# A change to a kernel

A Trainium2 kernel in Tile. Each change is traced through the code before it is run; then its result is given, and at the end why.

## The inputs

The reference program's inputs, by name, type and shape:

~~~text
x: float32 [3125, 256]
src: int32 [53125]
dst: int32 [53125]
edge_type_16: int32 [53125]
edge_weight: float32 [53125]
L0_gnn_thetas: float32 [3, 256, 256]
L0_gnn_phis: float32 [3, 256, 256]
L0_gnn_gammas: float32 [3, 256]
L0_gnn_betas: float32 [3, 256]
L1_gnn_basis1: float32 [8, 256, 256]
L1_gnn_att1: float32 [16, 8]
L1_gnn_root1: float32 [256, 256]
L1_gnn_bias1: float32 [256]
L1_gnn_ln1_g: float32 [256]
L1_gnn_ln1_b: float32 [256]
L1_gnn_basis2: float32 [8, 256, 256]
L1_gnn_att2: float32 [16, 8]
L1_gnn_root2: float32 [256, 256]
L1_gnn_bias2: float32 [256]
L1_gnn_ln2_g: float32 [256]
L1_gnn_ln2_b: float32 [256]
L2_gnn_W: float32 [256, 256]
L2_gnn_b: float32 [256]
L3_gnn_Wqkv: float32 [256, 768]
L3_gnn_bqkv: float32 [768]
L3_gnn_ln_attn_g: float32 [256]
L3_gnn_ln_attn_b: float32 [256]
L3_gnn_ln_res_g: float32 [256]
L3_gnn_ln_res_b: float32 [256]
L3_gnn_W_in: float32 [256, 1024]
L3_gnn_b_in: float32 [1024]
L3_gnn_W_out: float32 [1024, 256]
L3_gnn_b_out: float32 [256]
~~~

## The kernel

This version passes the check below. Parts that the changes do not touch are left out, as marked.

~~~python
from contextlib import ExitStack
import numpy as np
import concourse.bass as bass
import concourse.tile as tile
from concourse import mybir
from concourse._compat import with_exitstack
F32 = mybir.dt.float32
BF = mybir.dt.bfloat16
I32 = mybir.dt.int32
AF = mybir.ActivationFunctionType
OP = mybir.AluOpType
AX = mybir.AxisListType
PSUM = bass.MemoryType.PSUM
DRAM = bass.MemoryType.DRAM
N = 3125
E = 53125
D = 256
T = 25
KS = [42, 24, 22, 21, 20, 20, 19, 18, 18, 17, 17, 17, 16, 16, 15, 15, 14, 14, 14, 13, 13, 12, 11, 10, 9]
NRS = [128] * 24 + [53]
SO = [sum(KS[:j]) for j in range(T)]
# ... lines 22 to 25 left out
KP = [k + 1 for k in KS]
# ... lines 27 to 41 left out
    if (KP[_j], NRS[_j]) not in MOFF:
# ... lines 43 to 48 left out
        kp, o, w = KP[j], MOFF[(KP[j], NRS[j])], WID[j]
# ... lines 50 to 58 left out
def bc(t, free, off=0, parts=None):
    a = t if isinstance(t, bass.AP) else t[:]
    p = list(a.ap[0])
    if parts is not None:
        p = [p[0], parts]
    return bass.AP(tensor=a.tensor, offset=a.offset + off, ap=[p] + [list(f) for f in free])
class Kern:
    def __init__(self, tc, ins, out, stop=None):
        self.tc, self.nc, self.i, self.out, self.stop = tc, tc.nc, ins, out, stop
        self.done = False
    def gather(self, out, table, idx, axis=0):
        self.nc.gpsimd.indirect_dma_start(
            out=out, out_offset=None, in_=table,
            in_offset=bass.IndirectOffsetOnAxis(ap=idx, axis=axis))
# ... lines 73 to 81 left out
        self.pos = self.cst.tile([128, S], I32, name="pos_nm")
        self.mask = self.cst.tile([128, S], F32, name="mask_nm")
# ... lines 84 to 91 left out
        self.x1t = self.dr.tile([T * 128, 256], F32, name="x1t")
        self.h1t = self.dr.tile([T * 128, 256], F32, name="h1t")
        self.yt = self.dr.tile([T * 128, 256], F32, name="yt")
        self.qvt = self.dr.tile([T * 128, 512], F32, name="qvt")
        self.kt = self.dr.tile([T * 128, 256], F32, name="kt")
        self.fl = [self.dr.tile([3, 128 * KP[j]], F32, name=f"fl{j}") for j in range(T)]
        self.xpc = ExitStack()
        xpp = self.xpc.enter_context(tc.tile_pool(name="xpp", bufs=1, side="right"))
        self.xp = [xpp.tile([128, D], F32, name=f"xp{j}") for j in range(T)]
# ... lines 101 to 125 left out
        with tc.tile_pool(name="fin", bufs=1) as fp, tc.tile_pool(name="finp", bufs=1, space=PSUM) as fpp:
# ... lines 127 to 135 left out
    def dump(self, tiles, key):
        if self.stop != key:
            return False
        for j in range(T):
            nr = NRS[j]
            self.scatter(tiles[j][:nr], j)
        self.done = True
        return True
    def scatter(self, src, j):
        nr = NRS[j]
        self.nc.gpsimd.indirect_dma_start(
            out=self.out, out_offset=bass.IndirectOffsetOnAxis(ap=self.nperm[:nr, j:j + 1], axis=0),
            in_=src, in_offset=None)
# ... lines 149 to 152 left out
        self.ident = cst.tile([128, 128], F32, name="ident")
# ... lines 154 to 162 left out
        self.ones = cst.tile([128, 128], F32, name="ones")
# ... lines 164 to 169 left out
        self.iop = cst.tile([128, 1], F32, name="iop")
        nc.gpsimd.iota(self.iop, pattern=[[0, 1]], base=0, channel_multiplier=1,
                       allow_small_or_imprecise_dtypes=True)
# ... lines 173 to 180 left out
        wp = ctx.enter_context(tc.tile_pool(name="w0", bufs=1))
        self.w0 = [wp.tile([128, 2, 512], F32, name=f"w0_{l}") for l in range(3)]
# ... lines 183 to 187 left out
        with tc.tile_pool(name="w0l", bufs=2) as lp, tc.tile_pool(name="w0p", bufs=2, space=PSUM) as pp:
# ... lines 189 to 200 left out
    def pre(self, ctx):
        nc, tc = self.nc, self.tc
        p = ctx.enter_context(tc.tile_pool(name="pre", bufs=1))
        pp = ctx.enter_context(tc.tile_pool(name="prep", bufs=2, space=PSUM))
# ... lines 205 to 234 left out
        zt = p.tile([1, PADF * 3], F32, name="zt")
# ... lines 236 to 242 left out
            tp = p2.tile([128, 2, 128], F32, name="tp")
# ... lines 244 to 256 left out
            pq = p2.tile([128, 256], F32, name="pq")
# ... lines 258 to 269 left out
        ep = pp.tile([128, T], F32, name="ep", tag="sm")
        nc.tensor.matmul(ep, self.uincl, cnt, start=True, stop=False)
        nc.tensor.matmul(ep, self.ones, cum, start=False, stop=True)
# ... lines 273 to 287 left out
        nc.vector.tensor_tensor(oh, bc(pay, [[5, T], [0, 64]], off=2), bc(self.iocb, [[0, T], [1, 64]]), OP.is_equal)
# ... lines 289 to 298 left out
        bp = pp.tile([128, 64], F32, name="bp", tag="sm")
        nc.tensor.matmul(bp, self.ustr, rr, start=True, stop=False)
        nc.tensor.matmul(bp, tb, self.ltstr, start=False, stop=True)
# ... lines 302 to 335 left out
        nc.vector.tensor_copy(self.key, ip_s[:, 2])
        t0 = self.tabs[0]
# ... lines 338 to 353 stand in the diff
            nc.vector.scalar_tensor_tensor(kc, self.key, 3.0, self.kcb, OP.mult, OP.add)
            nc.vector.tensor_scalar(f[:, T:2 * T], kc, float(3 * PADF), None, OP.is_gt)
            with tc.tile_pool(name="chk", bufs=1) as cp:
# ... lines 357 to 387 left out
                ps = tp_.tile([128, 2, 128], F32, name="tp")
# ... lines 389 to 392 left out
        def fetch(j):
            K, nr = KS[j], NRS[j]
            blk = bp.tile([128, KS[0] + 1, 3], F32, name="blk")
            tot = (2 * PADF + E) * 3
            w = (K + 1) * 3
            view = self.etab[0:tot // w * w].rearrange("(a b) -> a b", b=w)
            self.gather(blk[:nr, :K + 1].rearrange("p a b -> p (a b)"), view, self.idxb[:nr, j:j + 1], axis=1)
            m = self.mask[:nr, SO[j]:SO[j] + K]
            nc.vector.tensor_scalar(m, self.ioc[:nr, :K], self.key[:nr, j:j + 1], float(K + 1), OP.add, OP.is_ge)
            d = bp.tile([128, KS[0]], F32, name="dsel")
# ... lines 403 to 431 stand in the diff
                et = ep.tile([16, 1024], F32, name="et16")
# ... lines 433 to 447 stand in the diff
            if l == 0:
                fetch(0)
# ... lines 450 to 473 stand in the diff
                        nc.vector.tensor_tensor(acc[:nr, :g], prev[:nr, :g, :256], t[:nr, :g, :256], OP.max)
                        if g < 4:
# ... lines 476 to 504 stand in the diff
            sc = st.tile([128, 2, 2], F32, name=f"sc{l}")
            ve = st.tile([128, 2], F32, name=f"ve{l}")
# ... lines 507 to 510 left out
            nc.vector.tensor_tensor(ve, mv[:, :, 0], sc[:, 0], OP.mult)
            nc.vector.tensor_tensor(sc[:, 1], self.bet[:, l], ve, OP.subtract)
            for c0 in range(0, N, 512):
# ... lines 514 to 551 stand in the diff
        mv = pool.tile([128, 2], F32, name="ln_mv", bufs=4)
        rs = pool.tile([128, 1], F32, name="ln_rs", bufs=4)
        nc.vector.bn_stats(st[:nr], u)
# ... lines 555 to 560 stand in the diff
        nc = self.nc
# ... lines 562 to 568 stand in the diff
        return t
    def L1(self, ctx):
        nc, tc = self.nc, self.tc
        wp = ctx.enter_context(tc.tile_pool(name="l1w", bufs=1))
        em = wp.tile([128, MTOT], F32, name="emask")
        nc.scalar.dma_start(em, self.i["emask"])
        basis, root, bias, lg, lb = [], [], [], [], []
        for li in (1, 2):
# ... lines 577 to 589 left out
        w2 = wp.tile([128, 2, 256], F32, name="w2")
        nc.scalar.dma_start(w2, self.i["L2_gnn_W"].rearrange("(k p) o -> p k o", p=128))
        rc = wp.tile([128, T], F32, name="rc")
        nc.vector.tensor_scalar(rc, self.key, 1.0, None, OP.add)
        self.dinv = self.cst.tile([128, T], F32, name="dinv")
# ... lines 595 to 605 stand in the diff
                K, kp, nr, nch, wd = KS[j], KP[j], NRS[j], NCH[j], WID[j]
                mv = wk.tile([128, mvw], F32, name="mv")
                o = MOFF[(kp, nr)]
                nc.vector.tensor_tensor(
                    mv[:, :nch * wd * 8].rearrange("p (c w b) -> p c w b", c=nch, w=wd),
                    bc(em, [[wd, nch], [1, wd], [0, 8]], off=o),
                    bc(self.coef, [[16, nch], [0, wd], [1, 8]], off=CO[j] * 16 + li * 8), OP.mult)
                halves = [(0, min(nr, 64))] + ([(64, nr)] if nr > 64 else [])
                zt = [zp_.tile([128, 2, 512], F32, name="z") for _ in halves]
# ... lines 615 to 624 stand in the diff
                    n0, n1 = WIN[j][c]
                    for q, (a, b) in enumerate(halves):
# ... lines 627 to 629 left out
                        for h in range(2):
                            off = (c * wd + s0 - n0) * 8
                            nc.tensor.matmul(zt[q][:, h, (s0 - a) * 8:(s1 - a) * 8], g[:, h * 128:(h + 1) * 128],
                                             mv[:, off:off + (s1 - s0) * 8],
# ... lines 634 to 674 stand in the diff
        wq = wp.tile([128, 2, 768], F32, name="wq")
        nc.scalar.dma_start(wq, self.i["L3_gnn_Wqkv"].rearrange("(k p) o -> p k o", p=128))
        bq = wp.tile([1, 768], F32, name="bq")
        nc.scalar.dma_start(bq, self.i["L3_gnn_bqkv"].rearrange("(a b) -> a b", a=1))
        b2 = self.bcl(wp, "b2", self.i["L2_gnn_b"])
        ag = self.bcl(wp, "ag", self.i["L3_gnn_ln_attn_g"])
        ab = self.bcl(wp, "ab", self.i["L3_gnn_ln_attn_b"])
# ... lines 682 to 687 left out
        bi = wp.tile([128, 8], F32, name="bi")
        with nc.allow_non_contiguous_dma(reason="small"):
# ... lines 690 to 702 stand in the diff
                    g = gp.tile([128, 4, 256], F32, name="g2")
                    for k in range(min(4, K - k0)):
# ... lines 705 to 799 stand in the diff
        NT = 25
        big = ctx.enter_context(tc.tile_pool(name="sb", bufs=1))
# ... lines 802 to 809 left out
        xs = big.tile([P, NT, 256], F32, name="s_x")
        nc.sync.dma_start(xs, self.i["x"].rearrange("(t p) d -> p t d", p=P))
        dr = ctx.enter_context(tc.tile_pool(name="sdr", bufs=1, space=DRAM))
        tab = dr.tile([N, 256], F32, name="s_tab")
        htab = dr.tile([N, 4096], F32, name="s_h")
        qvt = dr.tile([N, 768], F32, name="s_qkv")
        scd = dr.tile([E, 8], F32, name="s_sc")
        mtd = dr.tile([N, 8], F32, name="s_m")
        ps2 = ctx.enter_context(tc.tile_pool(name="sps", bufs=2, space=PSUM))
        sm = ctx.enter_context(tc.tile_pool(name="ssm", bufs=2))
        dinv = big.tile([P, NT], F32, name="s_dinv")
# ... lines 821 to 826 left out
        def segsum(acc, width, build):
            with tc.tile_pool(name="sgg", bufs=2) as g, tc.tile_pool(name="sg1", bufs=1) as g1:
# ... lines 829 to 844 left out
        with tc.tile_pool(name="sl0", bufs=1) as b0:
            with ExitStack() as c1:
# ... lines 847 to 853 left out
                for l in range(3):
# ... lines 855 to 887 left out
                    for k in range(2):
                        nc.scalar.activation(hT[:, k], aT[:, k], AF.Relu, bias=sc[:, 1, k:k + 1], scale=sc[:, 0, k:k + 1])
            for t in range(NT):
                tp = ps2.tile([128, 2, 128], F32, name="s_tp")
# ... lines 892 to 898 stand in the diff
        with tc.tile_pool(name="sl1", bufs=1) as b1:
            nc.vector.tensor_copy(hs, xs)
            for li in (1, 2):
                with tc.tile_pool(name="sl1w", bufs=1) as bw, tc.tile_pool(name="sl1k", bufs=1) as bk:
# ... lines 903 to 927 left out
                with tc.tile_pool(name="sl1p", bufs=1) as bw, tc.tile_pool(name="sl1q", bufs=2) as bk:
# ... lines 929 to 937 left out
                    for t in range(NT):
# ... lines 939 to 945 left out
                        nc.vector.tensor_tensor(o15, o15, acc[:, t, :256], OP.add)
                        nc.vector.tensor_scalar(o15, o15, cnt[:, t:t + 1], None, OP.mult)
# ... lines 948 to 960 stand in the diff
            w2 = bw.tile([128, 2, 256], F32, name="s_w2")
            nc.sync.dma_start(w2, self.i["L2_gnn_W"].rearrange("(k p) o -> p k o", p=128))
# ... lines 963 to 972 left out
            for t in range(NT):
                u = bk.tile([P, 256], F32, name="s_u")
# ... lines 975 to 981 stand in the diff
            bq = self.bcl(bw, "s_bq", self.i["L3_gnn_bqkv"])
            ag = self.bcl(bw, "s_ag", self.i["L3_gnn_ln_attn_g"])
# ... lines 984 to 990 stand in the diff
                trn(h, ht)
                qk = bk.tile([P, 768], F32, name="s_qk")
# ... lines 993 to 1011 left out
            with tc.tile_pool(name="s_m1", bufs=1) as mp:
# ... lines 1013 to 1045 left out
        with tc.tile_pool(name="sl4", bufs=1) as bw, tc.tile_pool(name="sl4k", bufs=2) as bk:
# ... lines 1047 to 1056 left out
            for t in range(NT):
                rs = bk.tile([P, 8], F32, name="s_rs")
                nc.vector.tensor_scalar(rs, acc[:, t, 256:], 1e-30, None, OP.max)
                nc.vector.reciprocal(rs, rs)
                xx = bk.tile([P, 256], F32, name="s_xx")
                nc.vector.tensor_tensor(xx.rearrange("p (h d) -> p h d", d=32), acc[:, t, :256].rearrange("p (h d) -> p h d", d=32),
# ... lines 1063 to 1069 stand in the diff
                nc.vector.tensor_tensor(xx, xx, bo[:P], OP.add)
                yt = bk.tile([128, 2, P], F32, name="s_yt")
                trn(y, yt)
                gt = bk.tile([128, 8, P], F32, name="s_gt")
                for f in range(8):
                    ps = ps2.tile([128, 512], F32, name="s_ps")
                    for k in range(2):
                        nc.tensor.matmul(ps[:, :P], win[:, k, f * 128:(f + 1) * 128], yt[:, k], start=(k == 0), stop=(k == 1))
                    nc.scalar.activation(gt[:, f], ps[:, :P], AF.Gelu, bias=bi[:, f:f + 1])
                ps = ps2.tile([128, 512], F32, name="s_ps")
# ... lines 1080 to 1086 stand in the diff
_INS = ['x', 'src', 'dst', 'edge_type_16', 'edge_weight', 'L0_gnn_thetas', 'L0_gnn_phis', 'L0_gnn_gammas',
        'L0_gnn_betas', 'L1_gnn_basis1', 'L1_gnn_att1', 'L1_gnn_root1', 'L1_gnn_bias1', 'L1_gnn_ln1_g', 'L1_gnn_ln1_b',
# ... lines 1089 to 1105 left out
~~~

## The check

Each version is built for the chip and then run in the instruction-level simulator with its race detector on. The run must end, and the outputs must be finite and agree with the reference within bounds. A version can fail by a data race, a semaphore race, a deadlock, NaN or inf, wrong values, a read of memory that it has not written, or a refusal by the build. The simulator fills memory that was never written with NaN and refuses most reads of bytes that still belong to an earlier tile. Tile gives a tile its slot at its first write; tiles of one tag take their slots in the order in which the code first writes them, while other ready work may be reordered; a deadlock over slots is found when the kernel is built.

## Change 1, to the kernel above

~~~diff
--- before.py
+++ after.py
@@ -338,16 +338,36 @@
         nc.sync.dma_start(t0[:1536].rearrange("(c p) d -> p c d", p=128), pt[:, :12])
         nc.scalar.dma_start(t0[1536:3072].rearrange("(c p) d -> p c d", p=128), pt[:, 12:24])
         nc.scalar.dma_start(t0[3072:3125], pt[:53, 24])
+    def spawn(self, gen):
+        self.pend.append(gen)
+    def tick(self, n=1):
+        for _ in range(n):
+            for g in list(self.pend):
+                try:
+                    next(g)
+                except StopIteration:
+                    self.pend.remove(g)
+    def drain(self):
+        while self.pend:
+            self.tick()
     def L0(self, ctx):
         nc, tc = self.nc, self.tc
         bp = ctx.enter_context(tc.tile_pool(name="l0b", bufs=3))
-        gp = ctx.enter_context(tc.tile_pool(name="l0g", bufs=12))
+        gp = ctx.enter_context(tc.tile_pool(name="l0g", bufs=9))
         wk = ctx.enter_context(tc.tile_pool(name="l0w", bufs=2))
         st = ctx.enter_context(tc.tile_pool(name="l0s", bufs=1))
         pq_ = ctx.enter_context(tc.tile_pool(name="l0pq", bufs=2, space=PSUM))
         tp_ = ctx.enter_context(tc.tile_pool(name="l0tp", bufs=2, space=PSUM))
         pp_ = ctx.enter_context(tc.tile_pool(name="l0pp", bufs=3, space=PSUM))
-        blks, sels = {}, {}
+        ep = ctx.enter_context(tc.tile_pool(name="emp", bufs=2))
+        eps_ = ctx.enter_context(tc.tile_pool(name="emps", bufs=1, space=PSUM))
+        self.pend = []
+        blks, sels, fls = {}, {}, {}
+        att = st.tile([16, 16], F32, name="att")
+        nc.scalar.dma_start(att[:, :8], self.i["L1_gnn_att1"])
+        nc.scalar.dma_start(att[:, 8:], self.i["L1_gnn_att2"])
+        is15 = st.tile([16, 1], F32, name="is15")
+        nc.vector.tensor_scalar(is15, self.iop[:16], 15.0, None, OP.is_equal)
         def checks():
             f = self.flg
             kc = st.tile([128, T], F32, name="kc")
@@ -403,29 +423,38 @@
             sel = bp.tile([128, KS[0]], I32, name="sel")
             nc.vector.scalar_tensor_tensor(d[:nr, :K], blk[:nr, :K, 0], self.nf[:nr, j:j + 1], m, OP.subtract, OP.mult)
             nc.vector.tensor_scalar(sel[:nr, :K], d[:nr, :K], self.nf[:nr, j:j + 1], None, OP.add)
+            blks[j], sels[j] = blk, sel
+        def fetch2(j):
+            K, nr, blk = KS[j], NRS[j], blks[j]
             nc.vector.tensor_tensor(self.flg[:nr, j:j + 1], blk[:nr, K:K + 1, 0], self.nf[:nr, j:j + 1], OP.not_equal)
-            blks[j], sels[j] = blk, sel
+            fl = bp.tile([128, 3, KP[0]], F32, name="fl")
+            if nr < 128:
+                nc.vector.memset(fl, 0.0)
+            nc.vector.tensor_scalar(fl[:nr, 0, K:K + 1], self.iop[:nr], float(128 * j), None, OP.add)
+            nc.vector.tensor_copy(fl[:nr, 1, :K + 1], blk[:nr, :K + 1, 1])
+            nc.vector.tensor_tensor(fl[:nr, 2, :K], blk[:nr, :K, 2], self.mask[:nr, SO[j]:SO[j] + K], OP.mult)
+            nc.vector.tensor_copy(fl[:nr, 2, K:K + 1], blk[:nr, K:K + 1, 2])
+            fls[j] = fl
         def fetch_x(j):
             nr = NRS[j]
             self.gather(self.xp[j][:nr], self.i["x"], self.nperm[:nr, j:j + 1])
+            yield
+            yield
             tp = tp_.tile([128, 2, 128], F32, name="tp")
             for k in range(2):
                 nc.tensor.transpose(tp[:, k, :nr], self.xp[j][:nr, k * 128:(k + 1) * 128], self.ident[:nr, :nr])
+            yield
             nc.scalar.copy(self.xT[:, :, j * 128:j * 128 + nr], tp[:, :, :nr])
-        ep = ctx.enter_context(tc.tile_pool(name="emp", bufs=2))
-        eps_ = ctx.enter_context(tc.tile_pool(name="emps", bufs=1, space=PSUM))
-        att = st.tile([16, 16], F32, name="att")
-        nc.scalar.dma_start(att[:, :8], self.i["L1_gnn_att1"])
-        nc.scalar.dma_start(att[:, 8:], self.i["L1_gnn_att2"])
-        is15 = st.tile([16, 1], F32, name="is15")
-        nc.vector.tensor_scalar(is15, self.iop[:16], 15.0, None, OP.is_equal)
         def emprep(j):
             kp, nch, nr = KP[j], NCH[j], NRS[j]
             fl = self.fl[j]
             ema = ep.tile([KP[0], 128], F32, name="ema")
             nc.sync.dma_start(ema[:nch], fl[0:1, :nch * 128].rearrange("o (c e) -> (o c) e", e=128))
+            yield
+            yield
             ps = eps_.tile([128, 512], F32, name="emps")
             nc.tensor.transpose(ps[:, :nch], ema[:nch], self.ident[:nch, :nch])
+            yield
             nc.vector.tensor_copy(self.emi[:, CO[j]:CO[j] + nch], ps[:, :nch])
             for c0 in range(0, nch, 8):
                 g = min(8, nch - c0)
@@ -433,15 +462,47 @@
                 ew = ep.tile([16, 1024], F32, name="ew16")
                 nc.sync.dma_start(et[:, :g * 128], fl[1, c0 * 128:(c0 + g) * 128].partition_broadcast(16))
                 nc.sync.dma_start(ew[:, :g * 128], fl[2, c0 * 128:(c0 + g) * 128].partition_broadcast(16))
+                yield
                 nc.vector.scalar_tensor_tensor(et[:, :g * 128], et[:, :g * 128], self.iop[:16], ew[:, :g * 128], OP.is_equal, OP.mult)
                 q0 = (-(c0 * 128) + kp - 1) % kp
                 m = (g * 128 - q0 + kp - 1) // kp
                 v = bc(et, [[kp, m]], off=q0)
                 nc.vector.tensor_scalar(v, v, is15, None, OP.add)
+                yield
                 ps = eps_.tile([128, 512], F32, name="emps")
                 for c in range(g):
                     nc.tensor.matmul(ps[:, c * 16:c * 16 + 16], et[:, c * 128:c * 128 + 128], att, start=True, stop=True)
                 nc.scalar.copy(self.coef[:, CO[j] + c0:CO[j] + c0 + g].rearrange("p c b -> p (c b)"), ps[:, :g * 16])
+        def epil(l, j, acc, stat):
+            K, nr = KS[j], NRS[j]
+            pq = pq_.tile([128, 512], F32, name="pq")
+            for k in range(2):
+                nc.tensor.matmul(pq[:nr], self.xT[:, k, j * 128:j * 128 + nr], self.w0[l][:, k, :], start=(k == 0), stop=(k == 1))
+            nc.vector.tensor_tensor(acc[:nr, 0:2], acc[:nr, 0:2], acc[:nr, 2:4], OP.max)
+            nc.vector.tensor_tensor(acc[:nr, 0], acc[:nr, 0], acc[:nr, 1], OP.max)
+            yield
+            nc.vector.tensor_tensor(acc[:nr, 0], acc[:nr, 0], pq[:nr, :256], OP.max)
+            nc.vector.tensor_tensor(acc[:nr, 1], acc[:nr, 0], pq[:nr, 256:], OP.add)
+            yield
+            tp = tp_.tile([128, 2, 128], F32, name="tp")
+            for k in range(2):
+                nc.tensor.transpose(tp[:, k, :nr], acc[:nr, 1, k * 128:(k + 1) * 128], self.ident[:nr, :nr])
+            nc.scalar.activation(self.xT[:, :, j * 128:j * 128 + nr], tp[:, :, :nr], AF.Relu)
+            yield
+            for k in range(2):
+                nc.vector.bn_stats(stat[:, k, j], self.xT[:, k, j * 128:j * 128 + nr])
+        def x1gen(j):
+            nr = NRS[j]
+            tp = tp_.tile([128, 2, 128], F32, name="tp")
+            for k in range(2):
+                nc.tensor.transpose(tp[:nr, k, :], self.xT[:, k, j * 128:j * 128 + nr], self.ident)
+            yield
+            u = wk.tile([128, 256], F32, name="ptl", bufs=4)
+            nc.vector.tensor_tensor(u[:nr], tp[:nr].rearrange("p a b -> p (a b)"), self.xp[j][:nr], OP.add)
+            yield from self.ln(wk, u[:nr], self.xp[j][:nr], nr)
+            nc.sync.dma_start(self.x1t[j * 128:j * 128 + nr], self.xp[j][:nr])
+            yield
+            yield from self.tr(tp_, self.xp[j], self.xT[:, :, j * 128:j * 128 + nr], nr)
         for l in range(3):
             stat = st.tile([128, 2, T, 6], F32, name=f"stat{l}")
             rl = 257 if l == 0 else 256
@@ -450,24 +511,23 @@
                 fetch(1)
             for j in range(T):
                 K, nr = KS[j], NRS[j]
-                acc = wk.tile([128, 4, 256], F32, name="acc")
-                chunks = [(k, min(4, K - k)) for k in range(0, K, 4)]
+                if l == 0:
+                    if j + 2 < T:
+                        fetch(j + 2)
+                    self.spawn(fetch_x(j))
+                    fetch2(j)
+                if l == 1:
+                    self.spawn(emprep(j))
+                acc = wk.tile([128, 4, 256], F32, name="acc", bufs=3)
                 prev = None
-                if l == 0:
-                    fl = bp.tile([128, 3, KP[0]], F32, name="fl")
-                    if nr < 128:
-                        nc.vector.memset(fl, 0.0)
-                    nc.vector.tensor_scalar(fl[:nr, 0, K:K + 1], self.iop[:nr], float(128 * j), None, OP.add)
-                    nc.vector.tensor_copy(fl[:nr, 1, :K + 1], blks[j][:nr, :K + 1, 1])
-                    nc.vector.tensor_tensor(fl[:nr, 2, :K], blks[j][:nr, :K, 2], self.mask[:nr, SO[j]:SO[j] + K], OP.mult)
-                    nc.vector.tensor_copy(fl[:nr, 2, K:K + 1], blks[j][:nr, K:K + 1, 2])
-                for ci, (k0, g) in enumerate(chunks):
+                for ci, k0 in enumerate(range(0, K, 4)):
+                    g = min(4, K - k0)
                     t = gp.tile([128, 4, 257], F32, name="g")
                     for k in range(g):
                         idx = sels[j][:nr, k0 + k:k0 + k + 1] if l == 0 else self.pos[:nr, SO[j] + k0 + k:SO[j] + k0 + k + 1]
                         self.gather(t[:nr, k, :rl], self.tabs[l][:N], idx)
                     if l == 0:
-                        nc.scalar.copy(fl[:nr, 0, k0:k0 + g], t[:nr, :g, 256])
+                        nc.scalar.copy(fls[j][:nr, 0, k0:k0 + g], t[:nr, :g, 256])
                     if ci == 0:
                         prev = t
                     elif ci == 1:
@@ -476,29 +536,14 @@
                             nc.vector.tensor_copy(acc[:nr, g:], prev[:nr, g:, :256])
                     else:
                         nc.vector.tensor_tensor(acc[:nr, :g], acc[:nr, :g], t[:nr, :g, :256], OP.max)
+                    self.tick()
                 if l == 0:
-                    nc.vector.tensor_copy(self.pos[:nr, SO[j]:SO[j] + K], fl[:nr, 0, :K])
-                    nc.sync.dma_start(self.fl[j].rearrange("d (p k) -> p d k", p=128), fl[:, :, :K + 1])
-                    fetch_x(j)
-                    if j + 2 < T:
-                        fetch(j + 2)
-                pq = pq_.tile([128, 512], F32, name="pq")
-                for k in range(2):
-                    nc.tensor.matmul(pq[:nr], self.xT[:, k, j * 128:j * 128 + nr], self.w0[l][:, k, :], start=(k == 0), stop=(k == 1))
-                nc.vector.tensor_tensor(acc[:nr, 0:2], acc[:nr, 0:2], acc[:nr, 2:4], OP.max)
-                nc.vector.tensor_tensor(acc[:nr, 0], acc[:nr, 0], acc[:nr, 1], OP.max)
-                nc.vector.tensor_tensor(acc[:nr, 0], acc[:nr, 0], pq[:nr, :256], OP.max)
-                nc.vector.tensor_tensor(acc[:nr, 1], acc[:nr, 0], pq[:nr, 256:], OP.add)
-                tp = tp_.tile([128, 2, 128], F32, name="tp")
-                for k in range(2):
-                    nc.tensor.transpose(tp[:, k, :nr], acc[:nr, 1, k * 128:(k + 1) * 128], self.ident[:nr, :nr])
-                nc.scalar.activation(self.xT[:, :, j * 128:j * 128 + nr], tp[:, :, :nr], AF.Relu)
-                for k in range(2):
-                    nc.vector.bn_stats(stat[:, k, j], self.xT[:, k, j * 128:j * 128 + nr])
-                if l == 1:
-                    emprep(j)
-                if l == 0 and j == 3:
-                    checks()
+                    nc.vector.tensor_copy(self.pos[:nr, SO[j]:SO[j] + K], fls[j][:nr, 0, :K])
+                    nc.sync.dma_start(self.fl[j].rearrange("d (p k) -> p d k", p=128), fls[j][:, :, :K + 1])
+                    if j == 3:
+                        checks()
+                self.spawn(epil(l, j, acc, stat))
+            self.drain()
             mv = st.tile([128, 2, 2], F32, name=f"mv{l}")
             for k in range(2):
                 nc.vector.bn_aggr(mv[:, k], stat[:, k].rearrange("p a b -> p (a b)"))
@@ -514,38 +559,20 @@
                 c1 = min(c0 + 512, N)
                 for k in range(2):
                     nc.scalar.activation(self.xT[:, k, c0:c1], self.xT[:, k, c0:c1], AF.Relu, bias=sc[:, 1, k:k + 1], scale=sc[:, 0, k:k + 1])
-                if l < 2:
-                    for j in range(c0 // 128, (c1 + 127) // 128):
-                        nr = NRS[j]
+                for j in range(c0 // 128, (c1 + 127) // 128):
+                    nr = NRS[j]
+                    if l < 2:
                         pq = pp_.tile([128, 256], F32, name="pp")
                         for k in range(2):
                             nc.tensor.matmul(pq[:nr], self.xT[:, k, j * 128:j * 128 + nr], self.w0[l + 1][:, k, :256], start=(k == 0), stop=(k == 1))
                         ptl = wk.tile([128, 256], F32, name="ptl", bufs=4)
                         nc.vector.tensor_copy(ptl[:nr], pq[:nr])
                         nc.sync.dma_start(self.tabs[l + 1][j * 128:j * 128 + nr], ptl[:nr])
-            if l == 2 and self.stop != "h02":
-                for j in range(T):
-                    nr = NRS[j]
-                    tp = tp_.tile([128, 2, 128], F32, name="tp")
-                    for k in range(2):
-                        nc.tensor.transpose(tp[:nr, k, :], self.xT[:, k, j * 128:j * 128 + nr], self.ident)
-                    u = wk.tile([128, 256], F32, name="ptl", bufs=4)
-                    nc.vector.tensor_tensor(u[:nr], tp[:nr].rearrange("p a b -> p (a b)"), self.xp[j][:nr], OP.add)
-                    self.ln(wk, u[:nr], self.xp[j][:nr], nr)
-                    nc.sync.dma_start(self.x1t[j * 128:j * 128 + nr], self.xp[j][:nr])
-                    self.tr(tp_, self.xp[j], self.xT[:, :, j * 128:j * 128 + nr], nr)
-                self.dump(self.xp, "x1")
-            if self.stop == f"h0{l}":
-                for j in range(T):
-                    nr = NRS[j]
-                    tp = tp_.tile([128, 2, 128], F32, name="tp")
-                    for k in range(2):
-                        nc.tensor.transpose(tp[:nr, k, :], self.xT[:, k, j * 128:j * 128 + nr], self.ident)
-                    o = wk.tile([128, 256], F32, name="ptl", bufs=4)
-                    nc.vector.tensor_copy(o[:nr], tp[:nr].rearrange("p a b -> p (a b)"))
-                    self.scatter(o[:nr], j)
-                self.done = True
-                return
+                    else:
+                        self.spawn(x1gen(j))
+                        self.tick()
+            self.drain()
+        self.dump(self.xp, "x1")
     def ln(self, pool, u, out, nr):
         nc = self.nc
         st = pool.tile([128, 6], F32, name="ln_st", bufs=4)
@@ -555,6 +582,7 @@
         nc.vector.bn_aggr(mv[:nr], st[:nr])
         nc.vector.tensor_scalar(rs[:nr], mv[:nr, 1:2], EPS, None, OP.add)
         nc.scalar.activation(rs[:nr], rs[:nr], AF.Sqrt)
+        yield
         nc.vector.reciprocal(rs[:nr], rs[:nr])
         nc.vector.tensor_scalar(out, u, mv[:nr, 0:1], rs[:nr], OP.subtract, OP.mult)
     def tr(self, psp, src, dst, nr, name="tp"):
@@ -562,7 +590,11 @@
         tp = psp.tile([128, 2, 128], F32, name=name)
         for k in range(2):
             nc.tensor.transpose(tp[:, k, :nr], src[:nr, k * 128:(k + 1) * 128], self.ident[:nr, :nr])
+        yield
         nc.scalar.copy(dst, tp[:, :, :nr])
+    def lnf(self, *a):
+        for _ in self.ln(*a):
+            pass
     def bcl(self, pool, name, ap):
         t = pool.tile([128, ap.shape[0]], F32, name=name)
         self.nc.scalar.dma_start(t, ap.partition_broadcast(128))
@@ -595,11 +627,53 @@
         nc.scalar.activation(self.dinv, rc, AF.Sqrt)
         nc.vector.reciprocal(self.dinv, self.dinv)
         nc.vector.reciprocal(rc, rc)
-        gp = ctx.enter_context(tc.tile_pool(name="l1g", bufs=20))
+        gp = ctx.enter_context(tc.tile_pool(name="l1g", bufs=24))
         wk = ctx.enter_context(tc.tile_pool(name="l1k", bufs=2))
         zp_ = ctx.enter_context(tc.tile_pool(name="l1z", bufs=2, space=PSUM))
         yp_ = ctx.enter_context(tc.tile_pool(name="l1y", bufs=1, space=PSUM))
         mvw = max(NCH[j] * WID[j] * 8 for j in range(T))
+        def epil(li, j, zt, zs, halves):
+            nr = NRS[j]
+            q = len(halves) - 1
+            self.evac(zs, zt, halves, q)
+            y2 = yp_.tile([128, 256], F32, name="y2")
+            for h in range(2):
+                nc.tensor.matmul(y2[:nr], self.xT[:, h, j * 128:j * 128 + nr], root[li][:, h], start=(h == 0), stop=False)
+            nc.tensor.matmul(y2[:nr], self.ones[0:1, :nr], bias[li], start=False, stop=True)
+            yield
+            yp = yp_.tile([128, 256], F32, name="yp")
+            for b in range(8):
+                for h in range(2):
+                    nc.tensor.matmul(yp[:nr], zs[:, h, b, :nr], basis[li][:, b, h, :], start=(b + h == 0), stop=(b + h == 8))
+                if b == 3:
+                    yield
+            yield
+            t = wk.tile([128, 256], F32, name="t")
+            nc.scalar.activation(t[:nr], yp[:nr], AF.Copy, scale=rc[:nr, j:j + 1])
+            u = wk.tile([128, 256], F32, name="u")
+            nc.vector.tensor_tensor(u[:nr], t[:nr], y2[:nr], OP.add)
+            yield from self.ln(wk, u[:nr], t[:nr], nr)
+            nc.vector.tensor_tensor(t[:nr], t[:nr], lg[li][:nr], OP.mult)
+            nc.vector.tensor_tensor(t[:nr], t[:nr], lb[li][:nr], OP.add)
+            if li == 0:
+                hh = wk.tile([128, 256], F32, name="hh")
+                nc.scalar.activation(hh[:nr], t[:nr], AF.Relu)
+                nc.sync.dma_start(self.h1t[j * 128:j * 128 + nr], hh[:nr])
+                yield
+                yield from self.tr(yp_, hh, self.xT[:, :, j * 128:j * 128 + nr], nr)
+            else:
+                nc.vector.scalar_tensor_tensor(u[:nr], t[:nr], 0.0, self.xp[j][:nr], OP.max, OP.add)
+                yield from self.ln(wk, u[:nr], self.xp[j][:nr], nr)
+                yield
+                xt = wk.tile([128, 2, 128], F32, name="xt")
+                yield from self.tr(yp_, self.xp[j], xt[:, :, :nr], nr)
+                yw = yp_.tile([128, 256], F32, name="yw")
+                for h in range(2):
+                    nc.tensor.matmul(yw[:nr], xt[:, h, :nr], w2[:, h], start=(h == 0), stop=(h == 1))
+                yield
+                hh = wk.tile([128, 256], F32, name="hh")
+                nc.scalar.activation(hh[:nr], yw[:nr], AF.Copy, scale=self.dinv[:nr, j:j + 1])
+                nc.sync.dma_start(self.yt[j * 128:j * 128 + nr], hh[:nr])
         for li in range(2):
             table = (self.x1t, self.h1t)[li]
             for j in range(T):
@@ -615,10 +689,6 @@
                 first = [True, True]
                 zs = wk.tile([128, 2, 8, 128], F32, name="zs")
                 done = 0
-                def evac(q):
-                    a, b = halves[q]
-                    for h in range(2):
-                        nc.scalar.copy(zs[:, h, :, a:b], bc(zt[q], [[1, 8], [8, b - a]], off=h * 512))
                 for c in range(nch):
                     g = gp.tile([128, 256], F32, name="gx")
                     self.gather(g, table[:N], self.emi[:, CO[j] + c:CO[j] + c + 1])
@@ -634,41 +704,17 @@
                                              start=first[q], stop=True, skip_group_check=True)
                         first[q] = False
                     if done == 0 and len(halves) == 2 and n1 >= 64 and (c + 1 == nch or WIN[j][c + 1][0] >= 64):
-                        evac(0)
+                        self.evac(zs, zt, halves, 0)
                         done = 1
-                evac(len(halves) - 1)
-                yp = yp_.tile([128, 256], F32, name="yp")
-                for b in range(8):
-                    for h in range(2):
-                        nc.tensor.matmul(yp[:nr], zs[:, h, b, :nr], basis[li][:, b, h, :], start=(b + h == 0), stop=(b + h == 8))
-                y2 = yp_.tile([128, 256], F32, name="y2")
-                for h in range(2):
-                    nc.tensor.matmul(y2[:nr], self.xT[:, h, j * 128:j * 128 + nr], root[li][:, h], start=(h == 0), stop=False)
-                nc.tensor.matmul(y2[:nr], self.ones[0:1, :nr], bias[li], start=False, stop=True)
-                t = wk.tile([128, 256], F32, name="t")
-                nc.scalar.activation(t[:nr], yp[:nr], AF.Copy, scale=rc[:nr, j:j + 1])
-                u = wk.tile([128, 256], F32, name="u")
-                nc.vector.tensor_tensor(u[:nr], t[:nr], y2[:nr], OP.add)
-                self.ln(wk, u[:nr], t[:nr], nr)
-                nc.vector.tensor_tensor(t[:nr], t[:nr], lg[li][:nr], OP.mult)
-                nc.vector.tensor_tensor(t[:nr], t[:nr], lb[li][:nr], OP.add)
-                if li == 0:
-                    hh = wk.tile([128, 256], F32, name="hh")
-                    nc.scalar.activation(hh[:nr], t[:nr], AF.Relu)
-                    nc.sync.dma_start(self.h1t[j * 128:j * 128 + nr], hh[:nr])
-                    self.tr(yp_, hh, self.xT[:, :, j * 128:j * 128 + nr], nr)
-                else:
-                    nc.vector.scalar_tensor_tensor(u[:nr], t[:nr], 0.0, self.xp[j][:nr], OP.max, OP.add)
-                    self.ln(wk, u[:nr], self.xp[j][:nr], nr)
-                    xt = wk.tile([128, 2, 128], F32, name="xt")
-                    self.tr(yp_, self.xp[j], xt[:, :, :nr], nr)
-                    yw = yp_.tile([128, 256], F32, name="yp")
-                    for h in range(2):
-                        nc.tensor.matmul(yw[:nr], xt[:, h, :nr], w2[:, h], start=(h == 0), stop=(h == 1))
-                    hh = wk.tile([128, 256], F32, name="hh")
-                    nc.scalar.activation(hh[:nr], yw[:nr], AF.Copy, scale=self.dinv[:nr, j:j + 1])
-                    nc.sync.dma_start(self.yt[j * 128:j * 128 + nr], hh[:nr])
+                    if c % 2 == 1:
+                        self.tick()
+                self.spawn(epil(li, j, zt, zs, halves))
+            self.drain()
         self.dump(self.xp, "x2")
+    def evac(self, zs, zt, halves, q):
+        a, b = halves[q]
+        for h in range(2):
+            self.nc.scalar.copy(zs[:, h, :, a:b], bc(zt[q], [[1, 8], [8, b - a]], off=h * 512))
     def L23(self, ctx):
         nc, tc = self.nc, self.tc
         wp = ctx.enter_context(tc.tile_pool(name="l3w", bufs=1))
@@ -690,13 +736,39 @@
             nc.scalar.dma_start(bi, self.i["L3_gnn_b_in"].rearrange("(k p) -> p k", p=128))
         bo = wp.tile([1, 256], F32, name="bo")
         nc.scalar.dma_start(bo, self.i["L3_gnn_b_out"].rearrange("(a b) -> a b", a=1))
+        self.pend = []
         with ExitStack() as c1:
             gp = c1.enter_context(tc.tile_pool(name="l2g", bufs=10))
             wk = c1.enter_context(tc.tile_pool(name="l2k", bufs=3))
             pp = c1.enter_context(tc.tile_pool(name="l2p", bufs=2, space=PSUM))
+            def epil2(j, acc):
+                nr = NRS[j]
+                u = wk.tile([128, 256], F32, name="u")
+                nc.vector.scalar_tensor_tensor(u[:nr], acc[:nr], self.dinv[:nr, j:j + 1], b2[:nr], OP.mult, OP.add)
+                nc.vector.scalar_tensor_tensor(u[:nr], u[:nr], 0.0, self.xp[j][:nr], OP.max, OP.add)
+                yield from self.ln(wk, u[:nr], self.xp[j][:nr], nr)
+                h = wk.tile([128, 256], F32, name="h")
+                yield from self.ln(wk, self.xp[j][:nr], h[:nr], nr)
+                nc.vector.tensor_tensor(h[:nr], h[:nr], ag[:nr], OP.mult)
+                nc.vector.tensor_tensor(h[:nr], h[:nr], ab[:nr], OP.add)
+                yield
+                ht = wk.tile([128, 2, 128], F32, name="ht")
+                yield from self.tr(pp, h, ht[:, :, :nr], nr)
+                qp = pp.tile([128, 768], F32, name="qp")
+                for a, b in ((0, 512), (512, 768)):
+                    for k in range(2):
+                        nc.tensor.matmul(qp[:nr, a:b], ht[:, k, :nr], wq[:, k, a:b], start=(k == 0), stop=False)
+                    nc.tensor.matmul(qp[:nr, a:b], self.ones[0:1, :nr], bq[:, a:b], start=False, stop=True)
+                yield
+                qs = wk.tile([128, 768], F32, name="qs")
+                nc.scalar.activation(qs[:nr, :256], qp[:nr, :256], AF.Copy, scale=1.0 / 16.0)
+                nc.scalar.copy(qs[:nr, 256:512], qp[:nr, 512:])
+                nc.scalar.copy(qs[:nr, 512:], qp[:nr, 256:512])
+                nc.sync.dma_start(self.qvt[j * 128:j * 128 + nr], qs[:nr, :512])
+                nc.sync.dma_start(self.kt[j * 128:j * 128 + nr], qs[:nr, 512:])
             for j in range(T):
                 K, nr = KS[j], NRS[j]
-                acc = wk.tile([128, 256], F32, name="acc")
+                acc = wk.tile([128, 256], F32, name="acc", bufs=4)
                 nc.sync.dma_start(acc[:nr], self.yt[j * 128:j * 128 + nr])
                 nc.vector.tensor_scalar(acc[:nr], acc[:nr], 2.0, None, OP.mult)
                 for k0 in range(0, K, 4):
@@ -705,95 +777,94 @@
                         s = SO[j] + k0 + k
                         self.gather(g[:nr, k], self.yt[:N], self.pos[:nr, s:s + 1])
                         nc.vector.scalar_tensor_tensor(acc[:nr], g[:nr, k], self.mask[:nr, s:s + 1], acc[:nr], OP.mult, OP.add)
-                u = wk.tile([128, 256], F32, name="u")
-                nc.vector.scalar_tensor_tensor(u[:nr], acc[:nr], self.dinv[:nr, j:j + 1], b2[:nr], OP.mult, OP.add)
-                nc.vector.scalar_tensor_tensor(u[:nr], u[:nr], 0.0, self.xp[j][:nr], OP.max, OP.add)
-                self.ln(wk, u[:nr], self.xp[j][:nr], nr)
-                h = wk.tile([128, 256], F32, name="h")
-                self.ln(wk, self.xp[j][:nr], h[:nr], nr)
-                nc.vector.tensor_tensor(h[:nr], h[:nr], ag[:nr], OP.mult)
-                nc.vector.tensor_tensor(h[:nr], h[:nr], ab[:nr], OP.add)
-                ht = wk.tile([128, 2, 128], F32, name="ht")
-                self.tr(pp, h, ht[:, :, :nr], nr)
-                qp = pp.tile([128, 768], F32, name="qp")
-                for a, b in ((0, 512), (512, 768)):
-                    for k in range(2):
-                        nc.tensor.matmul(qp[:nr, a:b], ht[:, k, :nr], wq[:, k, a:b], start=(k == 0), stop=False)
-                    nc.tensor.matmul(qp[:nr, a:b], self.ones[0:1, :nr], bq[:, a:b], start=False, stop=True)
-                qs = wk.tile([128, 768], F32, name="qs")
-                nc.scalar.activation(qs[:nr, :256], qp[:nr, :256], AF.Copy, scale=1.0 / 16.0)
-                nc.scalar.copy(qs[:nr, 256:512], qp[:nr, 512:])
-                nc.scalar.copy(qs[:nr, 512:], qp[:nr, 256:512])
-                nc.sync.dma_start(self.qvt[j * 128:j * 128 + nr], qs[:nr, :512])
-                nc.sync.dma_start(self.kt[j * 128:j * 128 + nr], qs[:nr, 512:])
+                    self.tick()
+                self.spawn(epil2(j, acc))
+            self.drain()
             if self.dump(self.xp, "x3"):
                 return
         gp = ctx.enter_context(tc.tile_pool(name="l3g", bufs=12))
         wk = ctx.enter_context(tc.tile_pool(name="l3k", bufs=2))
         pp = ctx.enter_context(tc.tile_pool(name="l3p", bufs=1, space=PSUM))
-        for j in range(T):
+        def score(own, vw, st, k0, gn, sc, nr):
+            pr = wk.tile([128, 4, 256], F32, name="pr", bufs=3)
+            nc.vector.tensor_tensor(pr[:nr, :gn], bc(vw, [[st, gn], [1, 256]], parts=nr), bc(own, [[0, gn], [1, 256]], off=512, parts=nr), OP.mult)
+            nc.vector.tensor_reduce(sc[:nr, k0:k0 + gn], pr[:nr, :gn].rearrange("p g (h d) -> p g h d", d=32), AX.X, OP.add)
+        def epil3(j, sc, mb, groups):
             K, nr = KS[j], NRS[j]
-            own = wk.tile([128, 768], F32, name="own")
-            nc.sync.dma_start(own[:nr, :512], self.qvt[j * 128:j * 128 + nr])
-            nc.sync.dma_start(own[:nr, 512:], self.kt[j * 128:j * 128 + nr])
-            mb = wk.tile([128, KS[0]], F32, name="mb")
-            nc.vector.tensor_scalar(mb[:nr, :K], self.mask[:nr, SO[j]:SO[j] + K], 1e30, -1e30, OP.mult, OP.add)
-            sc = wk.tile([128, KP[0], 8], F32, name="sc")
-            groups = []
-            for k0 in list(range(0, K, 4)) + [K]:
-                gn = min(4, K - k0) if k0 < K else 1
-                if k0 < K:
-                    g = gp.tile([128, 4, 512], F32, name="g3")
-                    for k in range(gn):
-                        s = SO[j] + k0 + k
-                        self.gather(g[:nr, k], self.qvt[:N], self.pos[:nr, s:s + 1])
-                    vw, st = g, 512
-                else:
-                    vw, st = own, 768
-                groups.append((vw, st, k0, gn))
-                pr = wk.tile([128, 4, 256], F32, name="pr", bufs=3)
-                nc.vector.tensor_tensor(pr[:nr, :gn], bc(vw, [[st, gn], [1, 256]], parts=nr), bc(own, [[0, gn], [1, 256]], off=512, parts=nr), OP.mult)
-                nc.vector.tensor_reduce(sc[:nr, k0:k0 + gn], pr[:nr, :gn].rearrange("p g (h d) -> p g h d", d=32), AX.X, OP.add)
             nc.vector.tensor_tensor(sc[:nr, :K], sc[:nr, :K], bc(mb, [[1, K], [0, 8]], parts=nr), OP.add)
             m = wk.tile([128, 3, 8], F32, name="m")
             nc.vector.tensor_reduce(m[:nr, 0], sc[:nr, :K + 1].rearrange("p k h -> p h k"), AX.X, OP.max)
             nc.vector.tensor_tensor(sc[:nr, :K + 1], sc[:nr, :K + 1], bc(m, [[0, K + 1], [1, 8]], parts=nr), OP.subtract)
             nc.scalar.activation(sc[:nr, :K + 1], sc[:nr, :K + 1], AF.Exp)
+            yield
             nc.vector.tensor_reduce(m[:nr, 1], sc[:nr, :K + 1].rearrange("p k h -> p h k"), AX.X, OP.add)
             nc.vector.reciprocal(m[:nr, 2], m[:nr, 1])
-            ap_ = pp.tile([128, 256], F32, name="ap")
-            for vw, st, k0, gn in groups:
+            ap_ = pp.tile([128, 256], F32, name="ap", bufs=2)
+            for gi, (vw, st, k0, gn) in enumerate(groups):
                 pr = wk.tile([128, 4, 256], F32, name="pr", bufs=3)
                 nc.vector.tensor_tensor(pr[:nr, :gn].rearrange("p g (h d) -> p g h d", d=32),
                                         bc(vw, [[st, gn], [32, 8], [1, 32]], off=256, parts=nr),
                                         bc(sc, [[8, gn], [1, 8], [0, 32]], off=k0 * 8, parts=nr), OP.mult)
                 for k in range(gn):
-                    nc.tensor.matmul(ap_[:nr], self.ident[:nr, :nr], pr[:nr, k], start=(k0 + k == 0), stop=(k0 + k == K))
-            xx = wk.tile([128, 256], F32, name="xx")
+                    nc.tensor.matmul(ap_[:nr], self.ident[:nr, :nr], pr[:nr, k], start=(gi == 0 and k == 0),
+                                     stop=(gi == len(groups) - 1 and k == gn - 1))
+                if gi % 2 == 1:
+                    yield
+            yield
+            xx = wk.tile([128, 256], F32, name="xx", bufs=3)
             nc.vector.tensor_tensor(xx[:nr].rearrange("p (h d) -> p h d", d=32), ap_[:nr].rearrange("p (h d) -> p h d", d=32),
                                     bc(m, [[1, 8], [0, 32]], off=16, parts=nr), OP.mult)
             nc.vector.tensor_tensor(xx[:nr], xx[:nr], self.xp[j][:nr], OP.add)
-            y = wk.tile([128, 256], F32, name="y")
-            self.ln(wk, xx[:nr], y[:nr], nr)
+            y = wk.tile([128, 256], F32, name="y", bufs=3)
+            yield from self.ln(wk, xx[:nr], y[:nr], nr)
             nc.vector.tensor_tensor(y[:nr], y[:nr], rg[:nr], OP.mult)
             nc.vector.tensor_tensor(y[:nr], y[:nr], rb[:nr], OP.add)
             nc.vector.tensor_tensor(xx[:nr], xx[:nr], self.xp[j][:nr], OP.add)
+            yield
             yt = wk.tile([128, 2, 128], F32, name="yt")
-            self.tr(pp, y, yt[:, :, :nr], nr)
+            yield from self.tr(pp, y, yt[:, :, :nr], nr)
             hp = pp.tile([128, 8, 128], F32, name="hp")
             gt = wk.tile([128, 8, 128], F32, name="gt")
             for f in range(8):
                 for k in range(2):
                     nc.tensor.matmul(hp[:, f, :nr], win[:, k, f * 128:(f + 1) * 128], yt[:, k, :nr], start=(k == 0), stop=(k == 1))
+                if f == 3:
+                    yield
+            yield
+            for f in range(8):
                 nc.scalar.activation(gt[:, f, :nr], hp[:, f, :nr], AF.Gelu, bias=bi[:, f:f + 1])
+            yield
             op = pp.tile([128, 256], F32, name="op")
             for f in range(8):
                 nc.tensor.matmul(op[:nr], gt[:, f, :nr], wout[:, f], start=(f == 0), stop=False)
             nc.tensor.matmul(op[:nr], self.ones[0:1, :nr], bo, start=False, stop=True)
+            yield
             nc.vector.tensor_tensor(y[:nr], op[:nr], xx[:nr], OP.add)
             fo = wk.tile([128, 256], F32, name="fo")
-            self.ln(wk, y[:nr], fo[:nr], nr)
+            yield from self.ln(wk, y[:nr], fo[:nr], nr)
+            yield
             self.scatter(fo[:nr], j)
+        for j in range(T):
+            K, nr = KS[j], NRS[j]
+            own = wk.tile([128, 768], F32, name="own", bufs=3)
+            nc.sync.dma_start(own[:nr, :512], self.qvt[j * 128:j * 128 + nr])
+            nc.sync.dma_start(own[:nr, 512:], self.kt[j * 128:j * 128 + nr])
+            mb = wk.tile([128, KS[0]], F32, name="mb", bufs=3)
+            nc.vector.tensor_scalar(mb[:nr, :K], self.mask[:nr, SO[j]:SO[j] + K], 1e30, -1e30, OP.mult, OP.add)
+            sc = wk.tile([128, KP[0], 8], F32, name="sc", bufs=3)
+            groups = [(own, 768, K, 1)]
+            score(own, own, 768, K, 1, sc, nr)
+            for k0 in range(0, K, 4):
+                gn = min(4, K - k0)
+                g = gp.tile([128, 4, 512], F32, name="g3")
+                for k in range(gn):
+                    s = SO[j] + k0 + k
+                    self.gather(g[:nr, k], self.qvt[:N], self.pos[:nr, s:s + 1])
+                groups.append((g, 2048 // 4, k0, gn))
+                score(own, g, 512, k0, gn, sc, nr)
+                self.tick()
+            self.spawn(epil3(j, sc, mb, groups))
+        self.drain()
     def slow(self, ctx):
         nc, tc = self.nc, self.tc
         P, C = EP, EC
@@ -892,7 +963,7 @@
                 for k in range(2):
                     nc.tensor.transpose(tp[:P, k], hT[:, k, t * P:(t + 1) * P], self.ident)
                 nc.vector.tensor_tensor(xs[:, t], xs[:, t], tp[:P].rearrange("p a b -> p (a b)"), OP.add)
-                self.ln(sm, xs[:, t], xs[:, t], P)
+                self.lnf(sm, xs[:, t], xs[:, t], P)
         big2 = ctx.enter_context(tc.tile_pool(name="sb2", bufs=1))
         hs = big2.tile([P, NT, 256], F32, name="s_hs")
         acc = big2.tile([P, NT, 264], F32, name="s_acc")
@@ -948,13 +1019,13 @@
                         nc.vector.tensor_tensor(o15, o15, ps[:P, :256], OP.add)
                         nc.vector.tensor_tensor(o15, o15, bias[:P], OP.add)
                         nc.vector.tensor_tensor(o15, o15, hs[:, t], OP.add)
-                        self.ln(bk, o15, o15, P)
+                        self.lnf(bk, o15, o15, P)
                         nc.vector.tensor_tensor(o15, o15, lg[:P], OP.mult)
                         nc.vector.tensor_tensor(o15, o15, lb[:P], OP.add)
                         nc.vector.tensor_scalar(hs[:, t], o15, 0.0, None, OP.max)
             for t in range(NT):
                 nc.vector.tensor_tensor(xs[:, t], xs[:, t], hs[:, t], OP.add)
-                self.ln(sm, xs[:, t], xs[:, t], P)
+                self.lnf(sm, xs[:, t], xs[:, t], P)
         def gather_tab(g, c, ix, fx, msg):
             self.gather(msg, tab[:], ix[:, 0:1])
         with tc.tile_pool(name="sl2", bufs=1) as bw, tc.tile_pool(name="sl2k", bufs=2) as bk:
@@ -975,7 +1046,7 @@
                 nc.vector.tensor_tensor(u, hs[:, t], acc[:, t, :256], OP.add)
                 nc.vector.scalar_tensor_tensor(u, u, dinv[:, t:t + 1], b2[:P], OP.mult, OP.add)
                 nc.vector.scalar_tensor_tensor(u, u, 0.0, xs[:, t], OP.max, OP.add)
-                self.ln(bk, u, xs[:, t], P)
+                self.lnf(bk, u, xs[:, t], P)
         with tc.tile_pool(name="sl3", bufs=1) as bw, tc.tile_pool(name="sl3k", bufs=2) as bk:
             wq = bw.tile([128, 2, 768], F32, name="s_wq")
             nc.sync.dma_start(wq, self.i["L3_gnn_Wqkv"].rearrange("(k p) o -> p k o", p=128))
@@ -984,7 +1055,7 @@
             ab = self.bcl(bw, "s_ab", self.i["L3_gnn_ln_attn_b"])
             for t in range(NT):
                 h = bk.tile([P, 256], F32, name="s_u")
-                self.ln(bk, xs[:, t], h, P)
+                self.lnf(bk, xs[:, t], h, P)
                 nc.vector.tensor_tensor(h, h, ag[:P], OP.mult)
                 nc.vector.tensor_tensor(h, h, ab[:P], OP.add)
                 ht = bk.tile([128, 2, P], F32, name="s_ht")
@@ -1063,7 +1134,7 @@
                                         bc(rs, [[1, 8], [0, 32]]), OP.mult)
                 nc.vector.tensor_tensor(xx, xx, xs[:, t], OP.add)
                 y = bk.tile([P, 256], F32, name="s_y")
-                self.ln(bk, xx, y, P)
+                self.lnf(bk, xx, y, P)
                 nc.vector.tensor_tensor(y, y, rg[:P], OP.mult)
                 nc.vector.tensor_tensor(y, y, rb[:P], OP.add)
                 nc.vector.tensor_tensor(xx, xx, xs[:, t], OP.add)
@@ -1080,7 +1151,7 @@
                 for f in range(8):
                     nc.tensor.matmul(ps[:P, :256], gt[:, f], wout[:, f], start=(f == 0), stop=(f == 7))
                 nc.vector.tensor_tensor(xx, xx, ps[:P, :256], OP.add)
-                self.ln(bk, xx, y, P)
+                self.lnf(bk, xx, y, P)
                 nc.sync.dma_start(self.out[t * P:(t + 1) * P], y)
 def emit(tc, ins, out, stop=None):
     Kern(tc, ins, out, stop).run()
~~~

### Trace

1. Hunks in order.
 - `spawn`/`tick`/`drain` are added. In L0, `l0g` goes 12 to 9, and `ep`, `eps_`, `att`, `is15` move up.
 - `fetch` is split into `fetch`/`fetch2` (tags `blk`, `sel`, `fl`, bufs 3). `fetch_x`, `emprep`, `epil` and `x1gen` become generators (tags `tp`, `pq`, `emps`, `et16`, `ew16`, `ptl`). `acc` gets bufs 3.
 - `ln` and `tr` become generators; `lnf` drives `ln` at once.
 - L1: `l1g` 20 to 24, deferred `epil`, `yw` gets its own PSUM tag, and `evac` becomes a method.
 - L2: deferred `epil2`, `acc` bufs 4.
 - L3: `score`, deferred `epil3`, `own`/`mb`/`sc`/`xx`/`y` bufs 3, `ap` bufs 2, and the `own` group goes first.
 - slow: `self.ln` becomes `self.lnf`.

2. PSUM banks, at 2 KiB each. L0: `pq` 2, `tp` 2, `pp` 3, `emps` 1, so 8. L1: `z` is [128,2,512] F32, 4 KiB, 2 banks times 2 bufs = 4; `y2`, `yp`, `tp`, `yw` 1 each, so 8. L2: `tp` 2 and `qp` (3 KiB, 2 banks) times 2, so 6. L3: `ap` 2, `tp` 1, `hp` 2, `op` 1, so 6. All fit in the 8 banks that the Trainium skill's PSUM page gives. The SBUF total cannot be formed, since the constants are partly left out.

3. L0, l=0: does `epil(j)` read `xT` before `fetch_x(j)` writes it? `fetch_x` needs four `next` calls to reach `nc.scalar.copy(self.xT...)`. The shortest tile, K=9 to 12, has 3 ticks. The fourth call then falls in the first tick of j+1 (or in `drain`), where `for g in list(self.pend)` meets `fetch_x(j)` before `epil(j)`, which was spawned later. The copy is coded before the matmul. Closed.

4. L0: `fetch(j + 2)` now runs at the start of j. `blk` and `sel` have 3 slots, so tile j+2 takes the slot of j-1. The last reads of j-1 are `fetch2(j-1)` and that tile's own gathers, all coded earlier and none of them deferred. `fls[j]` is filled by `fetch2(j)` and the copies of column 256, then read at the end of j. Closed.

5. L0, l=1: can the `emprep` generators block one another? `emprep(0)` needs 4 + 2*6 = 16 calls and tile 0 gives 11 ticks, so several are alive at once. `et16` has 2 slots and `emps` 1. An `et` tile waits for the matmul of the tile two before it. That matmul waits only for `emps` tiles coded before it, and their readers (`tensor_copy` to `emi`, `scalar.copy` to `coef`) need no new slot. Each `et` tile's matmul comes two calls after its load, with the generators in one list order, so the two orders agree and every wait points to a lower index. No cycle.

6. `x1gen`: each tick runs oldest first, coding the copy of j-4, the `tr` tile of j-3, the `u` add of j-1, then the new `tp` of j. Each of the two `tp` slots is released by an access coded before its next writer. Closed.

7. L1: `z` has 2 slots. At j+1, `zt[0]` reuses the slot freed by the mid-loop `self.evac(zs, zt, halves, 0)` of j. `zt[1]` of j is evacuated in the first `next`, at the tick after c=1. Tile j+1 reaches node 64 no earlier than about c=4 (K=9 or 10, about 12 nodes a chunk), so the evacuation is coded first. `zs`, 2 slots, is read by the third call, and every full tile gives at least 5 ticks. `xT` is rewritten for `li == 0` after its own `y2` matmuls. Closed.

8. L2: `g2` is consumed at once by `scalar_tensor_tensor`, so only `acc` (4 slots) crosses into the next tile. `epil2` waits on its own tiles in list order. Closed.

9. L3: how many `g3` tiles are alive? `gp` has `bufs=12`. For j=0, K=42, `range(0, K, 4)` gives 11 tiles, all kept in `groups` for `epil3`. During j=0 `self.pend` is empty, so its ticks do nothing; then `self.spawn(epil3(0, ...))` only appends.
 At j=1, K=24: k0=0 gathers the 12th `g3` tile, `score` reads it, and the tick runs `epil3(0)` as far as its first `yield`, after the `Exp`. That part does not read any `g3`.
 At k0=4 the 13th `g3` tile needs a slot. All 11 tiles of j=0 still have their value read ahead, `bc(vw, [[st, gn], [32, 8], [1, 32]], off=256, parts=nr)`, in the second `next` or later. That `next` is coded after this gather and its `score`.

10. Could reordering run the value reads first? The read itself does not need the 13th tile, but it writes `pr = wk.tile([128, 4, 256], F32, name="pr", bufs=3)`. `score` writes a tile of the same pool and tag. In code order the `pr` of `score(own, g, 512, 4, ...)` for j=1 comes before every `pr` of the second `next` of `epil3(0)`. Tiles of one tag are first written in code order, so:
 - the 13th gather waits for the release of a `g3` tile of j=0;
 - that release waits for the multiply in `epil3(0)`, which first-writes a later `pr`;
 - that `pr` waits for the first write of `score`'s `pr`;
 - that multiply reads the 13th `g3` tile.
 The cycle closes whatever the number of free `pr` slots.

11. Could a slot come free another way? The 12th `g3` tile belongs to j=1 and is held by `groups` for `epil3(1)`, spawned later still. `groups[0]` of j=0 is `own`, not a `g3` tile, so reading it frees nothing in `gp`. In the old code the whole value loop of j=0 stood before the first gather of j=1, so its 11 tiles could be released. The count 11 + 1 + 1 = 13 against 12 stands.

12. Remaining places. In `ap_`, start is at `gi == 0 and k == 0` and stop at the last group's last k, which is consistent with `own` first. `hp` groups follow one another, and a later `start` in a bank clears bits, not data. The visible calls of `ln` in slow use `lnf`. The body of `trn` is left out, so whether it calls `tr` is not judged.

13. Weighing: the slot cycle between `g3` and `pr` at j=1, k0=4 depends on fixed counts and not on timing. It is met while the slots are scheduled at build, ahead of any simulated result. Forecast: the build reports a deadlock in L3.

Verdict before the run: it deadlocks (chance of passing: 5 in 100).

### Result

The version deadlocked.

~~~text
DeadlockException: Deadlock detected!
Tile own_21501 (needed by I-21502, InstDMACopy from kernel.py::850) is waiting for a slot of tag 'own' (without tag= or offset=, a tile's tag is its name) of pool 'l3k' (bufs=3); all of that tag's slots are held by own_20954, own_21133, own_21303.
Tile g3_21163 (needed by I-21166, InstDMACopy from kernel.py::70) is waiting for a slot of tag 'g3' (without tag= or offset=, a tile's tag is its name) of pool 'l3g' (bufs=12); all of that tag's slots are held by g3_20963, g3_20979, g3_20995, g3_21011, g3_21027, g3_21043, g3_21059, g3_21075, g3_21091, g3_21107, g3_21123, g3_21142.
If the tiles on a line above must be live at the same time, raise bufs= for their tag or give some of them another tag.
  line 1173, in kernel: with tile.TileContext(nc) as tc:
~~~

## Trying a fix

Steps 9 and 10 found it: `g3_21163`, tile 1's second gather, is the 13th for the 12 slots of `l3g`. The `own_21501` line only follows from it, as `own_20954` is released by the same value loop. The value reads must be coded before that gather.

~~~diff
--- before.py
+++ after.py
@@ -857,4 +857,5 @@
             for k0 in range(0, K, 4):
                 gn = min(4, K - k0)
+                self.tick()
                 g = gp.tile([128, 4, 512], F32, name="g3")
                 for k in range(gn):
@@ -863,5 +864,4 @@
                 groups.append((g, 2048 // 4, k0, gn))
                 score(own, g, 512, k0, gn, sc, nr)
-                self.tick()
             self.spawn(epil3(j, sc, mb, groups))
         self.drain()
~~~

The tick at `k0=4` now codes the reads of `own` and of tile 0's first `g3` before the 13th gather, so at most 12 stay live; the next tick frees two more. Ticks per tile and all buffer sizes are unchanged, so `m`, `ap`, `hp`, `xx` and `y` keep their spacing of at least three ticks. The remaining risk is a fault elsewhere, such as in `trn`, whose body is left out, or a value error that the deadlock hid. Chance of passing: 82 in 100.

The patched version passed the check.

The run confirms that coding the reads of `own` and tile 0's first `g3` before the 13th gather ends the deadlock, and no hidden fault appeared; it was not run on a chip. The patch cures the fault for the check and keeps `bufs=12` and the deferral. It gives up coding each trip's gathers and `score` ahead of the epilogue step. Neither hunk ran alone. "tile 1's second gather": it is tile 1's second `g3` tile, and one tile takes up to four gathers. "The value reads must be coded before that gather" is too strict: one value read that frees a `g3` slot is enough there, and the patch leaves those of tile 0's other ten `g3` tiles after it.

## Why change 1 failed

A rule that is enough to close the cycle comes from the check's text: tiles of one tag are first written in code order. The multiplies that free a `g3` slot write `pr` tiles coded after the `pr` of the stalled `score`, so no reordering can bring them forward. The message names the slot waits; the `pr` link follows from the code and that rule. The kernel before the change coded all value reads of j=0 before any gather of j=1.

On a chip. The build stops while the instructions are being ordered, so no program exists and nothing reaches a chip.

The trace in hindsight. No deciding step failed: steps 9 and 10 hold. The `own` wait was not foreseen, but it is a consequence, not another cause. The pass of the patched version settles the open SBUF sum of step 2 for that version, whose pools are those of the failing one. It also settles `trn` of step 12 as far as the build and the check reach, since it stands there unaltered. No second fault was named.

To carry over. When epilogues are deferred into generators, count, for each tag, the tiles that all the pending ones still hold plus those that the later iterations have taken, at each new tile up to the call that frees the last held one, and compare the highest count with `bufs`. Where it is above `bufs`, check whether that freeing work first-writes a tag that the stalled iteration must write earlier in code order, or is otherwise held behind that iteration's work, as on one engine under `tc.manual_schedule()`.
